# A change to a kernel

A Trainium2 kernel in raw Bass. Each change is traced through the code before it is run; then its result is given, and at the end why.

## The inputs

From the reference program:

~~~python
kernel_name = 'mk_gnn_preln_d4_gnn_r8_ad1e23'
~~~

The reference program's inputs, by name, type and shape:

~~~text
x: float32 [6250, 128]
src: int32 [106250]
dst: int32 [106250]
edge_attr_128: float32 [106250, 128]
edge_attr_16: float32 [106250, 16]
edge_attr_32: float32 [106250, 32]
edge_weight: float32 [106250]
L0_gnn_w_in: float32 [128, 64]
L0_gnn_b_in: float32 [64]
L0_gnn_w_f1: float32 [32, 64]
L0_gnn_b_f1: float32 [64]
L0_gnn_w_f2: float32 [64, 64]
L0_gnn_b_f2: float32 [64]
L0_gnn_w_o1: float32 [64, 128]
L0_gnn_b_o1: float32 [128]
L0_gnn_w_o2: float32 [128, 128]
L0_gnn_b_o2: float32 [128]
L1_gnn_W: float32 [128, 128]
L1_gnn_b: float32 [128]
L2_gnn_Wq: float32 [128, 128]
L2_gnn_Wk: float32 [128, 128]
L2_gnn_Wv: float32 [128, 128]
L2_gnn_Wek: float32 [128, 128]
L2_gnn_Wev: float32 [128, 128]
L2_gnn_W_exp: float32 [8, 8]
L2_gnn_W_out: float32 [128, 128]
L3_gnn_We1: float32 [16, 256]
L3_gnn_be1: float32 [256]
L3_gnn_We2: float32 [256, 128]
L3_gnn_be2: float32 [128]
L3_gnn_eps: float32 [1]
L3_gnn_Wm1: float32 [128, 256]
L3_gnn_bm1: float32 [256]
L3_gnn_g1: float32 [256]
L3_gnn_b1: float32 [256]
L3_gnn_m1: float32 [256]
L3_gnn_v1: float32 [256]
L3_gnn_Wm2: float32 [256, 128]
L3_gnn_bm2: float32 [128]
L3_gnn_g2: float32 [128]
L3_gnn_b2: float32 [128]
L3_gnn_m2: float32 [128]
L3_gnn_v2: float32 [128]
~~~

## The kernel

This version passes the check below. Parts that the changes do not touch are left out, as marked.

~~~python
from contextlib import ExitStack
import concourse.bass as bass
from concourse import mybir
F32 = mybir.dt.float32
I32 = mybir.dt.int32
I16 = mybir.dt.int16
BF16 = mybir.dt.bfloat16
U8 = mybir.dt.uint8
ALU = mybir.AluOpType
ACT = mybir.ActivationFunctionType
AX_X = mybir.AxisListType.X
DVE = mybir.EngineType.DVE
PE = mybir.EngineType.PE
P = 128
N = 6250
E = 106250
D = 128
# ... lines 18 to 20 left out
G = 8
# ... lines 22 to 29 left out
NG2 = T2 // G
# ... lines 31 to 38 left out
H = 8
HD = D // H
# ... lines 41 to 48 left out
class Space:
# ... lines 50 to 57 left out
    def sb(self, name, shape, dt=F32):
        return self.ctx.enter_context(self.nc.sbuf_tensor(f"{self.tag}_{name}", shape, dt))
    def ps(self, name, shape, dt=F32):
        return self.ctx.enter_context(self.nc.psum_tensor(f"{self.tag}_{name}", shape, dt))
# ... lines 62 to 152 left out
def histograms(nc, K, Dr, A, s):
    NC = -(-T // P)
# ... lines 155 to 178 left out
    blk_row, blk_ready, weights, tiles_ready, tiles_hot, tiles_read = (s.sem(n) for n in ("blk_row", "blk", "weights", "tiles", "tiles_hot", "tiles_read"))
    summed, chain, off_done, root, zeroed, by_tile_ready, turned_ps, turned_ready = (
        s.sem(n) for n in ("summed", "chain", "off", "root", "zeroed", "by_tile", "turned_ps", "turned"))
# ... lines 182 to 187 left out
    with nc.Block() as block:
        @block.vector
        def _(dve):
# ... lines 191 to 195 left out
            nc.vector.tensor_sub(rel[:], K.dst_hi[:], p_big[:, 0:2, :].rearrange("p b n -> p (b n)")[:, 0:T]).then_inc(weights, 1)
            dve.wait_ge(weights, 1)
            nc.vector.tensor_mul(w[:, :, 1], K.ew[:], rel[:]).then_inc(weights, 1)
            dve.wait_ge(weights, 2)
            nc.vector.tensor_sub(w[:, :, 0], K.ew[:], w[:, :, 1]).then_inc(weights, 1)
            dve.wait_ge(weights, 3)
# ... lines 202 to 205 left out
            nc.vector.tensor_tensor(out=tile_hot[:, 0], in0=K.lane[:, 0:NB].unsqueeze(1).broadcast_to([P, NC, NB]),
                                    in1=tile_blk[:].unsqueeze(2).broadcast_to([P, NC, NB]), op=ALU.is_equal).then_inc(tiles_hot, 1)
# ... lines 208 to 210 left out
            with nc.vector.Fori(0, NG // 2) as i:
                for h in range(2):
# ... lines 213 to 217 left out
                    nc.vector.tensor_tensor(out=oh_lo[:, h], in0=K.lane16[:].unsqueeze(1).broadcast_to([P, G, P]),
                                            in1=K.src_lo16[:, cols].unsqueeze(2).broadcast_to([P, G, P]), op=ALU.is_equal).then_inc(src_hot, 1)
                    nc.vector.tensor_tensor(out=d_lo[:, h, 0:G // 2], in0=K.lane16[:].unsqueeze(1).broadcast_to([P, G // 2, P]),
                                            in1=K.dst_lo16[:, half].unsqueeze(2).broadcast_to([P, G // 2, P]), op=ALU.is_equal).then_inc(dst_hot, 1)
            dve.wait_ge(summed, 1)
# ... lines 223 to 228 left out
            nc.vector.tensor_scalar(room[:], tiles_i[:, 1:2], float(P), None, ALU.mult).then_inc(order, 1)
# ... lines 230 to 240 left out
            for k in range(2):
                nc.vector.tensor_scalar(spread[:, k, :], K.ident[0:NB, 0:NB], edge[:, k:k + 1], None, ALU.mult).then_inc(order, 1)
# ... lines 243 to 272 left out
        def _(pe):
# ... lines 274 to 299 left out
            pe.sem_inc(summed, 1)
# ... lines 301 to 321 left out
        def _(sp):
            sp.dma_start(Dr.by_src0[EP:EP2, :].rearrange("(t p) f -> p t f", p=P), K.pad_row[:].unsqueeze(1).broadcast_to([P, T2 - T, XR])).then_inc(wiped, 16)
# ... lines 324 to 330 left out
        def _(act):
# ... lines 332 to 340 left out
            def keep(g, h):
                act.wait_ge(free, g + 3)
                nc.scalar.copy(parts[:, bass.ds(g * G, G), :].rearrange("p t k -> p (t k)"), p_deg[:, h, 0:6 * G]).then_inc(deg_kept, 1)
# ... lines 344 to 351 left out
            for b in range(2, 4):
                last = min(4 * b + 4, 2 * NC)
                act.wait_ge(turned_ps, last)
                nc.scalar.copy(turned[:, 4 * b:last, :].rearrange("p k n -> p (k n)"), p_big[:, b, 0:(last - 4 * b) * P]).then_inc(turned_ready, 1)
            act.wait_ge(chain, 5)
            nc.scalar.activation(K.root[:], K.root[:], ACT.Sqrt).then_inc(root, 1)
def rows_of_ends(nc, K, Dr, s):
# ... lines 359 to 367 left out
    with nc.Block() as block:
# ... lines 369 to 384 left out
        def _(act):
            act.wait_ge(s_ready, 1)
            for c, n in chunks:
                nc.scalar.copy(turned_src[0:n, c, :], at(p_s, c, n)).then_inc(kept, 1)
# ... lines 389 to 443 left out
def nodes_before_filter(nc, K, Dr, s):
# ... lines 445 to 456 left out
    with nc.Block() as block:
# ... lines 458 to 464 left out
        def _(pe):
            def turn(i):
                pe.wait_ge(h_ready, i + 1)
                if i > 1:
                    pe.wait_ge(copied, i - 1)
                for r in range(R):
                    tr = nc.tensor.transpose(p_t[i % 2][:, r * D:(r + 1) * D], hs[:, i % 2, r, :], K.ident[:])
                tr.then_inc(turned, 1)
# ... lines 473 to 489 left out
        def _(dve):
            def copy(i):
                dve.wait_ge(turned, i + 1)
                if i > 1:
                    dve.wait_ge(projected, i - 1)
                nc.vector.tensor_copy(hT[:, i % 2], p_t[i % 2][:, 0:R * D]).then_inc(copied, 1)
# ... lines 496 to 501 left out
            nc.vector.tensor_tensor(out=bias[:], in0=K.b_f2[:].unsqueeze(1).broadcast_to([1, G, F0]),
                                    in1=p_b[0:1, 0:F0].unsqueeze(1).broadcast_to([1, G, F0]), op=ALU.add).then_inc(b_ready, 1)
# ... lines 504 to 507 left out
            for i in range(NI):
# ... lines 509 to 511 left out
                nc.vector.tensor_tensor(out=y[:], in0=p_y[i % 2][:, 0:R * F0].rearrange("p (r f) -> p r f", f=F0),
                                        in1=own[:].unsqueeze(1).broadcast_to([P, R, F0]), op=ALU.add).then_inc(y_ready, 1)
# ... lines 514 to 531 left out
def filter_edges(nc, K, Dr, A, s):
    L = 4
    C = G + 1
# ... lines 535 to 548 left out
    most, left = s.sb("place_most", [P, 2, NB, C], BF16), s.sb("place_left", [P, 2, NB, C], BF16)
    scrap, picked = s.sb("scrap", [P, G, P], BF16), s.sb("picked", [P, G, NB])
    before, among = s.sb("before", [P, 2, G]), s.sb("among", [P, 2, G])
# ... lines 552 to 563 left out
    (z_ready, sp_ready, w_ready, ws_ready, dhot_ready, hd_ready, hot_ready, loT_ready, new_ready, place_ready, first_ready,
     pos_ready, rows_ready, tick, chain, a_mag, a_exp, among_ready, picked_ready, before_ready, start16) = (
        s.sem(n) for n in ("z", "sp", "w", "ws", "dhot", "hd", "hot", "loT", "new", "place", "first", "pos", "rows",
# ... lines 567 to 569 left out
    with nc.Block() as block:
        @block.sync
        def _(sp_):
            def load(g, q):
# ... lines 574 to 577 left out
                nc.sync.dma_start(dst_b[:, q, :], Dr.dst16[:, edges].broadcast_to([P, GE])).then_inc(landed[q], 16)
                nc.sync.dma_start(src_b[:, q, :], Dr.src16[:, edges].broadcast_to([P, GE])).then_inc(landed[q], 16)
                nc.sync.dma_start(lo_b[:, q, :], Dr.lo16[:, edges].broadcast_to([P, GE])).then_inc(landed[q], 16)
# ... lines 581 to 600 left out
        def _(pe):
# ... lines 602 to 607 left out
            def filter_first(g, q, loads):
                pe.wait_ge(landed[q], loads * 96)
# ... lines 610 to 623 left out
            def targets(g, q, near_loads):
# ... lines 625 to 628 left out
                for j in range(G):
                    hot = dhot[:, q % 2, j * P:(j + 1) * P]
# ... lines 631 to 633 left out
            def group(g, q, near_loads, loads, last):
                h = q % 2
                pe.wait_ge(loT_ready, g + 1)
                pe.wait_ge(place_ready, g + 1)
                pe.wait_ge(picked_ready, g + 1)
                pe.sem_inc(tick, 1)
                for j in range(G):
                    to, of = p_first[:, j * NB:(j + 1) * NB], loT[:, h, j * P:(j + 1) * P]
                    nc.tensor.matmul(to, of, most[:, h, :, j], start=True, stop=False)
                    mm = nc.tensor.matmul(to, of, left[:, h, :, j], start=False, stop=True)
                mm.then_inc(first_ready, 1)
                if not last:
                    sources(g + 1, 1 - h)
                attributes(g, q, 0)
                targets(g, q, near_loads)
                attributes(g, q, 1)
                pe.wait_ge(sp_ready, g + 2)
                pe.wait_ge(ws_ready, g + 2)
                pe.sem_inc(tick, 1)
                nc.tensor.matmul(p_w[:].rearrange("p j c f -> p (j c f)"), ones16[0:F0, :], K.b_f2g[0:F0, :], start=True, stop=False, skip_group_check=True)
                for j in range(4):
                    mm = nc.tensor.matmul(p_w[:, j].rearrange("p c f -> p (c f)"), sp[:, j * P:(j + 1) * P], K.w_f2[:], start=False, stop=(j == 3), skip_group_check=True)
                mm.then_inc(w_ready, 2)
                if not last:
                    filter_first(g + 1, (q + 1) % L, loads)
# ... lines 659 to 666 left out
        def _(act):
# ... lines 668 to 679 left out
            def group(g, q, last, uses):
                h = q % 2
                for c in range(4):
                    if uses is not None and c % 2 == 0:
                        act.wait_ge(scattered[h][c // 2], uses * 16 * (G // 2))
                        act.sem_inc(tick, 1)
                    act.wait_ge(attr_ps, 4 * g + c + 1)
                    nc.scalar.copy(rows[:, h, 2 * c:2 * c + 2, 0:XM], p_attr[:, c % 2]).then_inc(attr_kept, 1)
                act.wait_ge(w_ready, 2 * g + 6)
                act.wait_ge(rows_ready, g + 1)
                act.sem_inc(tick, 1)
                for j in range(G):
                    ins = nc.scalar.activation(ws[:, h, j, :], p_w[:, j % 4, j // 4, :], ACT.Copy, scale=K.ew[:, bass.ds(g * G + j, 1)])
                ins.then_inc(ws_ready, 1)
                if not last:
                    softplus(g + 1, 1 - h)
# ... lines 696 to 705 left out
        def _(dve):
# ... lines 707 to 717 left out
            def source_hots(g, h):
# ... lines 719 to 721 left out
                nc.vector.tensor_tensor(out=oh_lo[:, h], in0=K.lane16[:].unsqueeze(1).broadcast_to([P, G, P]),
                                        in1=K.src_lo16[:, cols].unsqueeze(2).broadcast_to([P, G, P]), op=ALU.is_equal).then_inc(hot_ready, 1)
            def destination_hots(g, q, loads):
                dve.wait_ge(landed[q], loads * 96)
# ... lines 726 to 733 left out
            def places(g, h):
# ... lines 735 to 737 left out
                nc.vector.tensor_tensor_scan(out=place[:, h].rearrange("p n c -> p (n c)"), data0=carried[:].rearrange("p n c -> p (n c)"),
                                             data1=p_new[h].rearrange("p n c -> p (n c)"), initial=0.0,
                                             op0=ALU.mult, op1=ALU.add).then_inc(counted, 1)
# ... lines 741 to 743 left out
                nc.vector.tensor_tensor(out=left[:, h], in0=place[:, h], in1=most[:, h], op=ALU.subtract).then_inc(place_ready, 1)
# ... lines 745 to 749 left out
            def pick(g, h, first):
# ... lines 751 to 753 left out
                nc.vector.tensor_tensor(out=picked[:].rearrange("p j n -> p (j n)"), in0=p_first[:, 0:G * NB], in1=oh_hi[:, h].rearrange("p j n -> p (j n)"),
                                        op=ALU.mult).then_inc(picked_ready, 1)
# ... lines 756 to 775 left out
            def group(g, q, loads, uses, first, last):
                h = q % 2
                places(g, h)
                if not last:
                    source_hots(g + 1, 1 - h)
                    destination_hots(g + 1, (q + 1) % L, loads)
                    turned_hots(g + 1, (q + 1) % L)
                if not first:
                    products(g - 1, (q - 1) % L)
                neighbours(g, q)
                softplus(g, h)
                pick(g, h, first)
                count(g, h)
                positions(g, q, uses)
# ... lines 790 to 792 left out
            for q in range(L):
                group(q, q, 1 + (q + 1) // L, None, q == 0, False)
            with nc.vector.Fori(1, NG // L - 1) as i:
                for q in range(L):
                    group(i * L + q, q, i + 1 + (q + 1) // L, 2 * i - 1 + q // 2, False, False)
            for q in range(L):
                group(NG - L + q, q, NG // L, NG // 2 - 3 + q // 2, False, q == L - 1)
# ... lines 800 to 818 left out
def sum_by_source(nc, K, Dr, s):
    L = 4
    rows = s.sb("rows", [P, L, G, XR - XM])
    hot, hot8 = s.sb("hot", [P, L, G, P]), s.sb("hot8", [P, L, G, P], U8)
    none16 = s.sb("none16", [1, 512], BF16)
    p_sum = s.ps("p_sum", [F0, 2, G, P])
    landed = [s.sem(f"landed{q}") for q in range(L)]
    stored = [s.sem(f"stored{q}") for q in range(L)]
    hot_ready, summed, added, tick, noted, cleared, rel_ready, packed = (
        s.sem(n) for n in ("hot", "summed", "added", "tick", "noted", "cleared", "rel", "packed"))
    with nc.Block() as block:
        @block.sync
        def _(sp):
# ... lines 832 to 835 left out
            def again(g, q):
                sp.wait_ge(summed, g - L + 1)
# ... lines 838 to 847 left out
        def _(pool):
            def note(g, q, loads):
                pool.wait_ge(landed[q], loads * 16)
# ... lines 851 to 860 left out
        def _(act):
            def keep(g, q, loads):
                act.wait_ge(hot_ready, g + 1)
                act.wait_ge(stored[q], loads * 16)
                act.sem_inc(tick, 1)
                nc.scalar.copy(hot8[:, q].rearrange("p j n -> p (j n)"), hot[:, q].rearrange("p j n -> p (j n)")).then_inc(packed, 1)
# ... lines 867 to 878 left out
        def _(dve):
# ... lines 880 to 884 left out
            def hots(g, q):
# ... lines 886 to 889 left out
                nc.vector.tensor_tensor(out=hot[:, q], in0=K.lane[:].unsqueeze(1).broadcast_to([P, G, P]),
                                        in1=rel.unsqueeze(2).broadcast_to([P, G, P]), op=ALU.is_equal).then_inc(hot_ready, 1)
            def add(g, q):
                first = load_values(nc, DVE, K.srt_blk[0:1, bass.ds(g * G, 1)], NB)
                dve.wait_ge(summed, g + 1)
                dve.wait_ge(added, g + 2)
                window = K.acc[0:F0, bass.ds(first[0] * P, G * P)]
                nc.vector.tensor_tensor(out=window, in0=window, in1=p_sum[:, q % 2].rearrange("p j n -> p (j n)"), op=ALU.add).then_inc(added, 1)
# ... lines 898 to 901 left out
            full = (NG2 - 2) // L
            with nc.vector.Fori(0, full) as i:
# ... lines 904 to 906 left out
            for g in range(full * L, NG2):
# ... lines 908 to 911 left out
        def _(pe):
            pe.wait_ge(cleared, 1)
            def sums(g, q, loads):
                h = q % 2
                pe.wait_ge(landed[q], loads * 16)
                pe.sem_inc(tick, 1)
                slot = load_values(nc, PE, K.srt_slot[0:1, bass.ds(g * G, G)], G - 1)
                pe.wait_ge(hot_ready, g + 1)
                pe.wait_ge(added, g + 1)
                for b in range(2):
                    nc.tensor.matmul(p_sum[:, h, 4 * b:4 * b + 4, :].rearrange("p j n -> p (j n)"), none16[0:1, 0:F0], none16[0:1, :], start=True, stop=False, skip_group_check=True)
                for j in range(G):
                    mm = nc.tensor.matmul(p_sum[:, h, bass.ds(slot[j], 1), :].rearrange("p a n -> p (a n)"), rows[:, q, j, 0:F0], hot[:, q, j, :],
                                          start=False, stop=False, skip_group_check=True)
                mm.then_inc(summed, 1)
# ... lines 927 to 931 left out
def sorted_row(nc, K, Dr, s):
    NC, LAST = TP // P, T2 - TP + P
    turned, turned16 = s.sb("turned", [P, NC, P]), s.sb("turned16", [P, NC, P], BF16)
    last, gap, gap16 = s.sb("last", [P, NC + 1]), s.sb("gap", [P, NC, P]), s.sb("gap16", [P, NC, P], BF16)
    down, wrap, end16 = s.sb("down", [P, P]), s.sb("wrap", [P, P]), s.sb("end16", [1, 8], BF16)
    p_t = s.ps("p_t", [P, 2, -(-TP // 512), 512])
    p_first, p_prev = s.ps("p_first", [P, 1024]), s.ps("p_prev", [P, 512])
    t_ready, c_ready, f_ready, stored, made, prev_ready, gap_ready = (s.sem(n) for n in ("t", "c", "f", "stored", "made", "prev", "gap"))
    with nc.Block() as block:
        @block.tensor
        def _(pe):
# ... lines 943 to 950 left out
            nc.tensor.matmul(p_prev[:, 0:NC], down[:], last[:, 1:NC + 1], start=True, stop=False)
            nc.tensor.matmul(p_prev[:, 0:NC], wrap[:], last[:, 0:NC], start=False, stop=True).then_inc(prev_ready, 1)
        @block.vector
        def _(dve):
# ... lines 955 to 958 left out
            nc.vector.memset(last[:, 0:1], -1.0).then_inc(made, 1)
            nc.vector.memset(end16[:], -FAR).then_inc(gap_ready, 1)
            for k, to in enumerate((turned, turned16)):
# ... lines 962 to 965 left out
                if k == 0:
                    dve.wait_ge(c_ready, -(-NC // 4))
                    nc.vector.tensor_copy(last[:, 1:NC + 1], turned[:, :, P - 1]).then_inc(made, 1)
# ... lines 969 to 974 left out
            nc.vector.tensor_scalar(gap16[:], gap[:], -FAR, None, ALU.mult).then_inc(gap_ready, 1)
# ... lines 976 to 986 left out
def nodes_after_filter(nc, K, s):
    C = R * P
    mag, re, ln, both = (s.sb(n, [D, 2, C]) for n in ("mag", "relu", "ln", "both"))
    bias = s.sb("bias", [P, D])
    p_u = [s.ps(f"p_u{h}", [D, 2, 512]) for h in range(2)]
    p_o = [s.ps(f"p_o{h}", [P, 1024]) for h in range(2)]
    b_ready, bias_kept, u_ready, mag_ready, re_ready, e_ready, ln_ready, both_ready, o_ready, biased, added = (
        s.sem(n) for n in ("b", "bias_kept", "u", "mag", "relu", "e", "ln", "both", "o", "biased", "added"))
    with nc.Block() as block:
# ... lines 996 to 1034 left out
        def _(dve):
# ... lines 1036 to 1046 left out
            nc.vector.tensor_tensor(out=x(0), in0=x(0), in1=bias[:].unsqueeze(1).broadcast_to([P, R, D]), op=ALU.add).then_inc(biased, 1)
            soft(0)
            for i in range(NI):
                if i < NI - 1:
                    nc.vector.tensor_tensor(out=x(i + 1), in0=x(i + 1), in1=bias[:].unsqueeze(1).broadcast_to([P, R, D]), op=ALU.add).then_inc(biased, 1)
# ... lines 1052 to 1060 left out
def nodes_before_gcn(nc, K, Dr, s):
    hs, dh = s.sb("h", [P, R, D]), s.sb("dh", [P, R, D])
    p_t = s.ps("p_t", [P, 1024])
    h_ready, x_ready, dh_ready, turned, kept, stored, tick = (s.sem(n) for n in ("h", "x", "dh", "t", "kept", "stored", "tick"))
    with nc.Block() as block:
# ... lines 1066 to 1071 left out
        def _(dve):
# ... lines 1073 to 1075 left out
            with nc.vector.Fori(0, NI) as i:
# ... lines 1077 to 1081 left out
                nc.vector.tensor_tensor(out=dh[:], in0=hs[:], in1=K.dinv[:, bass.ds(i * R, R)].unsqueeze(2).broadcast_to([P, R, D]), op=ALU.mult).then_inc(dh_ready, 1)
# ... lines 1083 to 1101 left out
def sum_by_target(nc, K, Dr, s):
    L = 4
    idx = s.sb("idx", [P, L, G], I32)
    rows = s.sb("rows", [P, L, G, D])
    hot = s.sb("hot", [P, 2, G, P])
    p_sum = s.ps("p_sum", [D, 2, 4, P])
# ... lines 1108 to 1110 left out
    hot_ready, summed, added, tick, idx_ready = (s.sem(n) for n in ("hot", "summed", "added", "tick", "idx"))
    with nc.Block() as block:
        @block.gpsimd
        def _(pool):
            def fetch(g, q, again):
                pool.wait_ge(idx_ready, g + 1)
                pool.sem_inc(tick, 1)
                if again:
                    pool.wait_ge(summed, 2 * (g - L) + 6)
# ... lines 1120 to 1128 left out
        def _(act):
            def numbers(g, q, again):
# ... lines 1131 to 1133 left out
                nc.scalar.copy(idx[:, q, :], K.src_i[:, bass.ds(g * G, G)]).then_inc(idx_ready, 1)
            def group(g, q, again, ahead):
                if ahead:
                    numbers(g + 3, (q + 3) % L, again)
            for q in range(3):
                numbers(q, q, None)
            for q in range(L):
                group(q, q, 1 if q else None, True)
            with nc.scalar.Fori(1, NG // L - 1) as i:
                for q in range(L):
                    group(i * L + q, q, i + (q + 3) // L, True)
            for q in range(L):
                group(NG - L + q, q, NG // L - 1 + (q + 3) // L, q == 0)
        @block.vector
        def _(dve):
            dve.sem_inc(added, G)
            def one_hot(g, h, j):
                to, weight = K.dst_f[:, bass.ds(g * G + j, 1)], K.ew[:, bass.ds(g * G + j, 1)]
                ins = nc.vector.tensor_scalar(hot[:, h, j, :], K.lane[:, 0:P], to, weight, ALU.is_equal, ALU.mult)
                if j % 4 == 3:
                    ins.then_inc(hot_ready, 1)
            def group(g, q, last):
                at = load_values(nc, DVE, K.dst_i[0:1, bass.ds(g * G, G)], N)
                if not last:
                    dve.wait_ge(summed, 2 * g + 4)
                    dve.sem_inc(tick, 1)
                for j in range(G):
                    if not last:
                        one_hot(g + 1, (q + 1) % 2, j)
                    if j % 4 == 0:
                        dve.wait_ge(summed, 2 * g + j // 4 + 5)
                    dve.wait_ge(added, (g + 1) * G + j)
                    window = K.acc[:, bass.ds(at[j], P)]
                    nc.vector.tensor_tensor(out=window, in0=window, in1=p_sum[:, j // 4, j % 4, :], op=ALU.add).then_inc(added, 1)
            for j in range(G):
                one_hot(0, 0, j)
            with nc.vector.Fori(0, NG // L - 1) as i:
                for q in range(L):
                    group(i * L + q, q, False)
            for q in range(L):
                group(NG - L + q, q, q == L - 1)
        @block.tensor
        def _(pe):
            pe.sem_inc(summed, 4)
            with nc.tensor.Fori(0, NG // L) as i:
                for q in range(L):
                    g, h = i * L + q, q % 2
                    pe.wait_ge(fetched[q], (i + 1) * 16 * G + prior[q])
                    for c in range(2):
                        pe.wait_ge(hot_ready, 2 * g + c + 1)
                        pe.wait_ge(added, g * G + 4 * c + 4)
                        for j in range(4 * c, 4 * c + 4):
                            mm = nc.tensor.matmul(p_sum[:, c, j % 4, :], rows[:, q, j, :], hot[:, h, j, :], start=True, stop=True)
                        mm.then_inc(summed, 1)
def nodes_after_gcn(nc, K, s):
    C = R * P
    sums, t, z = s.sb("sums", [D, 2, C]), s.sb("t", [P, R, D]), s.sb("z", [P, R, D])
    p_o = [s.ps(f"p_o{h}", [P, 1024]) for h in range(2)]
    s_ready, o_ready, t_ready, z_ready, added = (s.sem(n) for n in ("s", "o", "t", "z", "added"))
    with nc.Block() as block:
        @block.scalar
        def _(act):
            for i in range(NI):
                if i > 1:
                    act.wait_ge(o_ready, i - 1)
                nc.scalar.copy(sums[:, i % 2], K.acc[:, i * C:(i + 1) * C]).then_inc(s_ready, 1)
# ... lines 1200 to 1209 left out
        def _(dve):
            for i in range(NI):
# ... lines 1212 to 1215 left out
                nc.vector.tensor_tensor(out=t[:], in0=p_o[i % 2][:, 0:C].rearrange("p (r d) -> p r d", d=D),
                                        in1=K.dinv[:, i * R:(i + 1) * R].unsqueeze(2).broadcast_to([P, R, D]), op=ALU.mult).then_inc(t_ready, 1)
# ... lines 1218 to 1221 left out
                nc.vector.tensor_tensor(out=z[:], in0=t[:], in1=K.b1[:].unsqueeze(1).broadcast_to([P, R, D]), op=ALU.add).then_inc(z_ready, 1)
# ... lines 1223 to 1226 left out
def nodes_before_attention(nc, K, Dr, s):
    hs, hT, rest = s.sb("h", [P, 2, R, D]), s.sb("hT", [P, 2, R, D]), s.sb("rest", [P, 4, D])
    kv = s.sb("kv", [P, 2, 4, 2 * D])
    p_t, p_q, p_kv = s.ps("p_t", [P, 1024]), s.ps("p_q", [P, 2, 4, D]), s.ps("p_kv", [P, 2, 2, 2, 2 * D])
# ... lines 1231 to 1233 left out
    with nc.Block() as block:
        @block.scalar
        def _(act):
            def keep(i):
                for c, (r, n) in enumerate(parts):
# ... lines 1239 to 1241 left out
                    nc.scalar.copy(kv[:, c, 0:n, :].rearrange("p n f -> p (n f)"), p_kv[:, c].rearrange("p b n f -> p (b n f)")[:, 0:n * 2 * D]).then_inc(kv_kept, 1)
# ... lines 1243 to 1250 left out
        def _(pe):
            def turn(i):
                pe.wait_ge(h_ready, i + 1)
                if i:
                    pe.wait_ge(copied, i)
                for r in range(R):
                    tr = nc.tensor.transpose(p_t[:, r * P:(r + 1) * P], hs[:, i % 2, r, :], K.ident[:])
                tr.then_inc(turned, 1)
# ... lines 1259 to 1268 left out
            turn(0)
            for i in range(NI):
                if i < NI - 1:
                    turn(i + 1)
                project(i)
        @block.vector
        def _(dve):
            def copy(i):
                dve.wait_ge(turned, i + 1)
                if i > 1:
                    dve.wait_ge(made, 2 * i - 2)
                nc.vector.tensor_copy(hT[:, i % 2].rearrange("p r d -> p (r d)"), p_t[:, 0:R * D]).then_inc(copied, 1)
            nc.vector.memset(K.q[:, NB:NB + 1, :, :], 0.0)
            copy(0)
            for i in range(NI):
                if i < NI - 1:
                    copy(i + 1)
# ... lines 1286 to 1297 left out
def attention_edges(nc, K, Dr, s):
    L = 4
    C = G // 2
# ... lines 1301 to 1305 left out
    score = s.sb("score", [P, 2, G * H])
    scoreT, logit = s.sb("scoreT", [G * H, 2, P]), s.sb("logit", [G * H, 2, P])
    p_q, p_l = s.ps("p_q", [P, 2, 2, C, D]), s.ps("p_l", [G * H, 4, P])
# ... lines 1309 to 1312 left out
    full = NG2 // L
# ... lines 1314 to 1318 left out
    with nc.Block() as block:
        @block.sync
        def _(sp):
            def load(g, q):
                nc.sync.dma_start(ekv[:, q], Dr.by_src0[bass.ds(g * GE, GE), 0:XM].rearrange("(j p) f -> p j f", p=P)).then_inc(landed[q], 16)
                nc.sync.dma_start(src_b[:, q, :], Dr.rel16[:, bass.ds(g * GE, GE)].broadcast_to([P, GE])).then_inc(landed[q], 16)
            def group(g, q, last):
                sp.wait_ge(kv_ready, 2 * g + 2)
                sp.sem_inc(tick, 1)
                nc.sync.dma_start(Dr.v2[bass.ds(g * GE, GE), :].rearrange("(j p) f -> p j f", p=P), kv[:, q, :, D:2 * D]).then_inc(v_stored[q], 16)
                if not last:
                    sp.wait_ge(shot_ready, g + 1)
                    sp.sem_inc(tick, 1)
                    load(g + L, q)
            for q in range(L):
                load(q, q)
            with nc.sync.Fori(0, full - 1) as i:
                for q in range(L):
                    group(i * L + q, q, False)
            for g in range(full * L - L, NG2):
                group(g, g % L, g + L >= NG2)
# ... lines 1340 to 1342 left out
        def _(pool):
# ... lines 1344 to 1355 left out
            with nc.gpsimd.Fori(1, full) as i:
                for q in range(L):
                    fetch(i * L + q, q, i)
            for q in range(NG2 % L):
                fetch(full * L + q, q, full)
        @block.scalar
        def _(act):
# ... lines 1363 to 1366 left out
            def numbers(g, q, again):
# ... lines 1368 to 1370 left out
                nc.scalar.copy(idx[:, q, :], K.srt_dst[:, bass.ds(g * G, G)]).then_inc(idx_ready, 1)
            def scores(g, h):
                act.wait_ge(turned, g + 3)
                nc.scalar.copy(scoreT[:, h, :], p_l[:, 0, :]).then_inc(scoreT_ready, 1)
            def logits(g, h, stores):
                act.wait_ge(mixed, g + 1)
                act.wait_ge(l_stored[h], stores * 16 + 16)
                nc.scalar.copy(logit[:, h, :], p_l[:, 1, :]).then_inc(logit_ready, 1)
                act.wait_ge(logit_ready, g + 2)
                act.sem_inc(tick, 1)
                nc.scalar.dma_start(Dr.logit[bass.ds(g * G * H, G * H), :], logit[:, h, :]).then_inc(l_stored[h], 16)
            def group(g, q, stores, again, ahead):
                h = q % 2
                if ahead:
                    numbers(g + 3, (q + 3) % L, again)
                if stores is not None:
                    scores(g - 1, 1 - h)
                    logits(g - 1, 1 - h, stores)
            for q in range(3):
                numbers(q, q, None)
            for q in range(L):
                group(q, q, (q - 1) // 2 if q else None, 1 if q else None, True)
            with nc.scalar.Fori(1, full - 1) as i:
                for q in range(L):
                    group(i * L + q, q, 2 * i + (q + 1) // 2 - 1, i + (q + 3) // L, True)
            for g in range(full * L - L, NG2):
                group(g, g % L, (g - 1) // 2, (g + 3) // L, g + 3 < NG2)
# ... lines 1398 to 1402 left out
        def _(dve):
            dve.sem_inc(prod_ready, 4)
            def one_hots(g, q, loads):
                dve.wait_ge(landed[q], loads * 32)
# ... lines 1407 to 1409 left out
            def group(g, q, i, last):
                h = q % 2
                if not last:
                    one_hots(g + 1, (q + 1) % L, i + 1 + (q + 1) // L)
                dve.wait_ge(fetched[q], (i + 1) * 16 * G + prior[q])
                dve.sem_inc(tick, 1)
                for c in range(2):
                    both = kv[:, q, C * c:C * c + C, :]
                    nc.vector.tensor_tensor(out=both, in0=both, in1=ekv[:, q, C * c:C * c + C, :], op=ALU.add).then_inc(kv_ready, 1)
                for c in range(2):
                    dve.wait_ge(kv_ready, 2 * g + c + 1)
                    dve.wait_ge(q_ready, 2 * g + c + 3)
                    dve.sem_inc(tick, 1)
                    nc.vector.tensor_tensor(out=prod[:, h, C * c:C * c + C, :], in0=p_q[:, h, c], in1=kv[:, q, C * c:C * c + C, 0:D], op=ALU.mult).then_inc(prod_ready, 1)
                dve.wait_ge(prod_ready, 2 * g + 6)
                dve.wait_ge(turned, g + 1)
                nc.vector.tensor_reduce(out=score[:, h, :], in_=prod[:, h].rearrange("p j (h d) -> p (j h) d", d=HD), axis=AX_X, op=ALU.add).then_inc(score_ready, 1)
            one_hots(0, 0, 1)
            with nc.vector.Fori(0, full - 1) as i:
                for q in range(L):
                    group(i * L + q, q, i, False)
            for g in range(full * L - L, NG2):
                group(g, g % L, g // L, g == NG2 - 1)
# ... lines 1433 to 1469 left out
def softmax_weights(nc, K, Dr, s):
    CH = P // H
# ... lines 1472 to 1481 left out
    p_row, p_col = s.ps("p_row", [1, 4, P]), s.ps("p_col", [P, 512])
# ... lines 1483 to 1487 left out
    def of_head(tile, h, first, n):
        return tile[h::H, first:first + n].rearrange("c (t e) -> c t e", e=P)
    def in_tiles(rows, h, first, n):
        return rows.rearrange("(c t h) e -> h c t e", h=H, c=CH)[h][:, first // P:(first + n) // P, :]
    with nc.Block() as block:
        @block.sync
        def _(sp):
            for h in range(H):
                nc.sync.dma_start(gap[h::H, 0:M], Dr.gap16[:, 0:EP2].rearrange("a (c m) -> (a c) m", c=CH)).then_inc(gap_landed, 16)
                nc.sync.dma_start(gap[h::H, M:M + 8],
                                  Dr.gap16[:, M:M + EP2].rearrange("a (c m) -> (a c) m", c=CH)[:, 0:8]).then_inc(gap_landed, 16)
            for k, (first, n) in enumerate(halves):
                for h in range(H // 2, H):
                    nc.sync.dma_start(of_head(a, h, first, n), in_tiles(Dr.logit, h, first, n)).then_inc(half_landed[k], 16)
            for k, (first, n) in enumerate(parts):
                sp.wait_ge(e_ready, k + 1)
                for h in range(H):
                    nc.sync.dma_start(in_tiles(Dr.expo, h, first, n), of_head(a, h, first, n)).then_inc(stored, 16)
            sp.wait_ge(stored, 16 * H * PARTS)
        @block.scalar
        def _(act):
            for k, (first, n) in enumerate(halves):
                for h in range(H // 2):
# ... lines 1511 to 1516 left out
        def _(dve):
            nc.vector.memset(run[:], 0.0).then_inc(runs, 1)
            dve.wait_ge(gap_landed, 32 * H)
# ... lines 1520 to 1524 left out
            dve.wait_ge(half_landed[0], 16 * H)
            nc.vector.tensor_tensor_scan(out=best[:, 0:HALF], data0=gap[:, 0:HALF], data1=a[:, 0:HALF], initial=-FAR, op0=ALU.add, op1=ALU.max).then_inc(forward, 1)
            dve.wait_ge(half_landed[1], 16 * H)
# ... lines 1528 to 1535 left out
            nc.vector.tensor_copy(row[:].rearrange("a k (h c) -> a k c h", c=CH), p_row[:].rearrange("a k (c h) -> a k c h", h=H)).then_inc(row_kept, 1)
# ... lines 1537 to 1540 left out
            for n, first in enumerate((0, 2)):
                nc.vector.tensor_copy(turned[:, n, :].rearrange("a (c h) -> a c h", h=H), run[:, n, first:first + P].rearrange("a (h c) -> a c h", c=CH)).then_inc(turned_ready, 1)
            dve.wait_ge(cols_ready, 2)
            nc.vector.tensor_copy(carry[:], p_col[:, 0:2]).then_inc(carried, 1)
            dve.wait_ge(carried, 1)
            for k, (first, n) in enumerate(parts):
                part = slice(first, first + n)
                for m, mask in enumerate((head, tail)):
                    nc.vector.scalar_tensor_tensor(out=best[:, part], in0=mask[:, part], scalar=carry[:, m:m + 1], in1=best[:, part], op0=ALU.add, op1=ALU.max).then_inc(best_ready, 1)
                    dve.wait_ge(best_ready, 2 * k + m + 1)
                nc.vector.tensor_sub(a[:, part], a[:, part], best[:, part]).then_inc(shifted, 1)
        @block.tensor
        def _(pe):
            pe.wait_ge(edges_ready, 4)
            for k in range(4):
                nc.tensor.transpose(p_row[0:1, k, :], edge[:, k:k + 1], K.ident[:]).then_inc(rows_ready, 1)
            pe.wait_ge(turned_ready, 2)
            for n in range(2):
                nc.tensor.transpose(p_col[:, n:n + 1], turned[0:1, n, :], K.ident[0:1, 0:1]).then_inc(cols_ready, 1)
def weighted_sums(nc, K, Dr, s):
    L = 4
    W = D + H
# ... lines 1563 to 1569 stand in the diff
    p_ex, p_all = s.ps("p_ex", [P, 2, 256]), s.ps("p_sum", [P, 2, Q, 512])
    p_sum = p_all[:, :, :, 0:3 * W].rearrange("p h c (s f) -> p h c s f", f=W)
    landed = [s.sem(f"landed{q}") for q in range(L)]
    hot_landed = [s.sem(f"hot{q}") for q in range(L)]
    t_ready, ex_ready, wv_ready, summed, added, tick, cleared, slots_ready, wiped, spread = (
        s.sem(n) for n in ("t", "ex", "wv", "summed", "added", "tick", "cleared", "slots", "wiped", "spread"))
    with nc.Block() as block:
        @block.sync
        def _(sp):
            def load(g, q):
                nc.sync.dma_start(vv[:, q], Dr.v2[bass.ds(g * GE, GE), :].rearrange("(j p) f -> p j f", p=P)).then_inc(landed[q], 16)
                nc.sync.dma_start(expT[:, q, :], Dr.expo[bass.ds(g * G * H, G * H), :]).then_inc(landed[q], 16)
                nc.sync.dma_start(hot8[:, q].rearrange("p j n -> p (j n)"), Dr.hots[bass.ds(g * P, P), :]).then_inc(hot_landed[q], 16)
            def again(g, q):
                sp.wait_ge(wv_ready, g - L + 1)
                sp.sem_inc(tick, 1)
                sp.wait_ge(spread, g - L + 1)
                sp.sem_inc(tick, 1)
                sp.wait_ge(t_ready, g - L + 1)
                sp.sem_inc(tick, 1)
                load(g, q)
            for q in range(L):
                load(q, q)
            with nc.sync.Fori(1, NG2 // L) as i:
                for q in range(L):
                    again(i * L + q, q)
            for q in range(NG2 % L):
                again(NG2 // L * L + q, q)
# ... lines 1598 to 1609 stand in the diff
            for q in range(NG2 % L):
# ... lines 1611 to 1620 stand in the diff
                act.sem_inc(tick, 1)
                nc.scalar.copy(hot[:, q % 2].rearrange("p j n -> p (j n)"), hot8[:, q].rearrange("p j n -> p (j n)")).then_inc(spread, 1)
# ... lines 1623 to 1648 stand in the diff
            nc.vector.memset(none[:], 0.0).then_inc(cleared, 1)
            blocks_of = K.srt_blk[:].rearrange("a (g j) -> a g j", j=G)
            for c, (o, n) in enumerate(parts):
                nc.vector.tensor_copy(firsts[:, :, c:c + 1], blocks_of[:, :, o:o + 1]).then_inc(slots_ready, 1)
            dve.wait_ge(slots_ready, Q)
            for c, (o, n) in enumerate(parts):
                nc.vector.tensor_tensor(out=slot_row[:, :, o:o + n], in0=blocks_of[:, :, o:o + n], in1=firsts[:, :, c:c + 1].broadcast_to([1, NG2, n]),
                                        op=ALU.subtract).then_inc(slots_ready, 1)
            def group(g, h):
                first = load_values(nc, DVE, firsts[0:1, bass.ds(g, 1), :].rearrange("a g c -> a (g c)"), NB)
                for c, (o, n) in enumerate(parts):
                    dve.wait_ge(summed, Q * g + c + 2 * Q + 1)
                    dve.sem_inc(tick, 1)
                    dve.wait_ge(added, Q * g + c + 2)
                    dve.sem_inc(tick, 1)
                    blocks = K.sums[:, bass.ds(first[c], n), :]
                    nc.vector.tensor_tensor(out=blocks, in0=blocks, in1=p_sum[:, h, c, 0:n], op=ALU.add).then_inc(added, 1)
            nc.vector.memset(K.sums[:], 0.0).then_inc(cleared, 1)
            dve.wait_ge(cleared, 2)
            with nc.vector.Fori(0, NG2 // 2) as i:
                for h in range(2):
                    group(i * 2 + h, h)
        @block.tensor
        def _(pe):
            pe.sem_inc(summed, 2 * Q)
            def turn(g, q, loads):
                pe.wait_ge(landed[q], loads * 32)
                pe.wait_ge(ex_ready, g + 1)
                pe.sem_inc(tick, 1)
                nc.tensor.transpose(p_ex[:, q % 2, 0:G * H], expT[:, q, :], K.ident[0:G * H, 0:G * H]).then_inc(t_ready, 1)
            def products(g, q):
                h = q % 2
                slot = load_values(nc, PE, slot_row[0:1, bass.ds(g, 1), :].rearrange("a g j -> a (g j)"), 2)
                pe.wait_ge(wv_ready, g + 1)
                pe.sem_inc(tick, 1)
                pe.wait_ge(spread, g + 1)
                pe.sem_inc(tick, 1)
                for c, (o, n) in enumerate(parts):
# ... lines 1687 to 1706 stand in the diff
    v, mean, diff, diffT = s.sb("v", [P, 2, R, D]), s.sb("mean", [P, R, D]), s.sb("diff", [P, R, D]), s.sb("diffT", [P, C])
    guard, rden = s.sb("guard", [P, NB, H]), s.sb("rden", [P, NB, H])
    p_t, p_o = s.ps("p_t", [P, 1024]), s.ps("p_o", [P, 1024])
    g_ready, r_ready, m_ready, diff_ready, turned, diffT_ready, o_ready, added, tick = (
        s.sem(n) for n in ("g", "r", "m", "diff", "turned", "diffT", "o", "added", "tick"))
    landed = [s.sem("landed0"), s.sem("landed1")]
    with nc.Block() as block:
        @block.sync
        def _(sp):
            table = Dr.kv.rearrange("(b p) f -> p b f", p=P)
            for i in range(NI):
                if i > 1:
                    sp.wait_ge(diff_ready, i - 1)
                nc.sync.dma_start(v[:, i % 2], table[:, i * R:(i + 1) * R, D:2 * D]).then_inc(landed[i % 2], 16)
        @block.vector
        def _(dve):
            nc.vector.tensor_scalar(guard[:], K.sums[:, 0:NB, D:D + H], 1e-30, None, ALU.max).then_inc(g_ready, 1)
            dve.wait_ge(g_ready, 1)
            nc.vector.reciprocal(rden[:], guard[:]).then_inc(r_ready, 1)
            dve.wait_ge(r_ready, 1)
            def differences(i):
# ... lines 1728 to 1731 left out
                nc.vector.tensor_tensor(out=mean[:].rearrange(heads, h=H), in0=K.sums[:, blocks, 0:D].rearrange(heads, h=H),
                                        in1=rden[:, blocks, :].unsqueeze(3).broadcast_to([P, R, H, HD]), op=ALU.mult).then_inc(m_ready, 1)
# ... lines 1734 to 1766 left out
        def _(act):
            for i in range(NI):
# ... lines 1769 to 1771 left out
                nc.scalar.copy(diffT[:], p_t[:, 0:C]).then_inc(diffT_ready, 1)
def nodes_before_gine(nc, K, Dr, s):
# ... lines 1774 to 1776 left out
    p_t, p_w, p_c = s.ps("p_t", [P, 1024]), s.ps("p_w", [P, 512]), s.ps("p_c", [P, 4, P])
    h_ready, tab_ready, turned, kept, stored, tick, w_ready, c_ready, blank, placed = (
        s.sem(n) for n in ("h", "tab", "t", "kept", "stored", "tick", "w", "c", "blank", "placed"))
    with nc.Block() as block:
# ... lines 1781 to 1807 left out
        def _(dve):
# ... lines 1809 to 1821 left out
            with nc.vector.Fori(0, NI) as i:
                dve.wait_ge(h_ready, i + 1)
                dve.wait_ge(stored, i * 16 + 16)
                nc.vector.tensor_tensor(out=tab[:], in0=hs[:], in1=bias[:].unsqueeze(1).broadcast_to([P, R, D]), op=ALU.add).then_inc(tab_ready, 1)
                dve.wait_ge(turned, i + 2)
                nc.vector.tensor_scalar(K.acc[:, in_step(i)], p_t[:, 0:R * P], own[:, 0:1], None, ALU.mult).then_inc(kept, 1)
# ... lines 1828 to 1840 left out
def sum_messages(nc, K, Dr, A, s):
    L = 4
# ... lines 1843 to 1845 left out
    hot = s.sb("hot", [P, 2, G, P])
    aT = s.sb("attrT", [P, L, P])
    p_sum = [s.ps(f"p_sum{h}", [D, 2, 4, P]) for h in range(2)]
    p_msg = [s.ps(f"p_msg{h}", [P, 2, 4, D]) for h in range(2)]
# ... lines 1850 to 1853 left out
    hot_ready, summed, added, tick, m_ready, pre_ready, msg_ready, idx_ready = (
        s.sem(n) for n in ("hot", "summed", "added", "tick", "m", "pre", "msg", "idx"))
    with nc.Block() as block:
# ... lines 1857 to 1883 left out
        def _(act):
            def numbers(g, q):
                nc.scalar.copy(idx[:, q, :], K.src_i[:, bass.ds(g * G, G)]).then_inc(idx_ready, 1)
            def group(g, q, fetches, ahead):
                if ahead:
                    act.wait_ge(fetched[q], fetches * 16 * G + prior[q])
                    act.sem_inc(tick, 1)
                    numbers(g + L, q)
                for c in range(2):
                    act.wait_ge(pre_ready, 2 * g + c + 5)
                    act.sem_inc(tick, 1)
                    part = msg[:, q % 2, 4 * c:4 * c + 4, :]
                    nc.scalar.activation(part, part, ACT.Relu).then_inc(msg_ready, 1)
            for q in range(L):
                numbers(q, q)
            with nc.scalar.Fori(0, NG // L - 1) as i:
                for q in range(L):
                    group(i * L + q, q, i + 1, True)
            for q in range(L):
                group(NG - L + q, q, NG // L, False)
        @block.vector
        def _(dve):
            def messages(g, q, fetches):
                dve.wait_ge(fetched[q], fetches * 16 * G + prior[q])
                dve.sem_inc(tick, 1)
                dve.wait_ge(summed, 2 * g + 2)
# ... lines 1910 to 1913 left out
            def one_hots(g, h):
                nc.vector.tensor_tensor(out=hot[:, h], in0=K.lane[:].unsqueeze(1).broadcast_to([P, G, P]),
                                        in1=K.dst_f[:, bass.ds(g * G, G)].unsqueeze(2).broadcast_to([P, G, P]), op=ALU.is_equal).then_inc(hot_ready, 1)
            def adds(g, h):
                at = load_values(nc, DVE, K.dst_i[0:1, bass.ds(g * G, G)], N)
                dve.wait_ge(summed, 2 * g + 6)
                dve.sem_inc(tick, 1)
                for j in range(G):
                    dve.wait_ge(added, (g + 2) * G + j)
                    place = K.acc[:, bass.ds(at[j], P)]
                    nc.vector.tensor_tensor(out=place, in0=place, in1=p_sum[h][:, j // 4, j % 4, :], op=ALU.add).then_inc(added, 1)
# ... lines 1925 to 1941 left out
        def _(pe):
            def projections(g, q, loads):
                pe.wait_ge(landed[q], loads * 16)
# ... lines 1945 to 1949 left out
            def sums(g, h):
# ... lines 1951 to 1953 left out
                for c in range(2):
                    pe.wait_ge(msg_ready, 2 * g + c + 1)
                    pe.sem_inc(tick, 1)
                    for j in range(4 * c, 4 * c + 4):
                        mm = nc.tensor.matmul(p_sum[h][:, c, j % 4, :], msg[:, h, j, :], hot[:, h, j, :], start=True, stop=True)
                    mm.then_inc(summed, 1)
            pe.sem_inc(summed, 4)
# ... lines 1961 to 1970 left out
def nodes_after_gine(nc, K, out, s):
# ... lines 1972 to 1978 left out
    p_u, p_o = s.ps("p_u", [P, 2, 2, 512]), s.ps("p_o", [P, 2, 512])
# ... lines 1980 to 1982 left out
    with nc.Block() as block:
        @block.vector
        def _(dve):
# ... lines 1986 to 2004 left out
            for i, (b, k) in enumerate(parts):
                h = i % 2
                dve.wait_ge(o_ready, i + 1)
                nc.vector.tensor_tensor(out=t[:, 0:k], in0=p_o[:, h, 0:k * D].rearrange("p (r d) -> p r d", d=D), in1=sc2[:].unsqueeze(1).broadcast_to([P, k, D]), op=ALU.mult).then_inc(t_ready, 1)
                dve.wait_ge(t_ready, i + 1)
                nc.vector.tensor_tensor(out=z[:, 0:k], in0=t[:, 0:k], in1=sh2[:].unsqueeze(1).broadcast_to([P, k, D]), op=ALU.add).then_inc(z_ready, 1)
# ... lines 2011 to 2059 left out
def build(nc, A, out):
# ... lines 2061 to 2065 left out
    Dr.gap16 = nc.dram_tensor("gap16", (1, EP2 + EP2 * H // P), BF16, kind=SCRATCH).ap()
# ... lines 2067 to 2071 left out
    Dr.logit = nc.dram_tensor("logit", (T2 * H, P), F32, kind=SCRATCH).ap()
    Dr.expo = nc.dram_tensor("expo", (T2 * H, P), F32, kind=SCRATCH).ap()
    Dr.table = nc.dram_tensor("table", (NR, D), F32, kind=SCRATCH).ap()
    with Space(nc, "k") as k:
# ... lines 2076 to 2082 left out
        K.base, K.mix = k.sb("base", [P, T2]), k.sb("mix", [G * H, G * H])
# ... lines 2084 to 2118 left out
        with Space(nc, "o") as o:
# ... lines 2120 to 2146 left out
            with Space(nc, "den") as d:
                K.sums = d.sb("sums", [P, NB + G // 2, D + H])
# ... lines 2149 to 2164 left out
def kernel(**inputs):
# ... lines 2166 to 2170 left out
    def edges(v, fill):
        return np.concatenate([v, np.full((EP - E,) + v.shape[1:], fill, v.dtype)])
# ... lines 2173 to 2185 left out
~~~

## The check

Each version is built for the chip and then run in the instruction-level simulator with its race detector on. The run must end, and the outputs must be finite and agree with the reference within bounds. A version can fail by a data race, a semaphore race, a deadlock, NaN or inf, wrong values, a read of memory that it has not written, or a refusal by the build. The simulator fills memory that was never written with NaN and refuses most reads of bytes that still belong to an earlier tile. The race detector takes semaphore waits and drains, with what follows from them, as order. Queue order serves between TensorE's matmuls and transposes, except in the row-tile case below; on another engine it does not order a compute instruction's write after an earlier compute instruction's read, whatever the distance. It also counts as data races, when nothing orders them, two engines on one PSUM bank and 32-partition quadrant, reads included; two matmuls from different row tiles of one tiling mode into one bank and quadrant; and two Pool instructions in which different Q7 cores both read or both write the same 16 partitions, the cores being counted from each operand's start partition. A wait on an engine's compute instruction covers its earlier compute instructions. Most reads of SBUF or PSUM bytes last written under another tensor's name are refused, padding included.

## Change 1, to the kernel above

~~~diff
--- before.py
+++ after.py
@@ -1563,7 +1563,7 @@
     parts = [(0, 3), (3, 3), (6, 2)]
     Q = len(parts)
     vv, expT = s.sb("vv", [P, L, G, D]), s.sb("expT", [G * H, L, P])
-    wv = s.sb("wv", [P, 2, G, W])
+    wv = s.sb("wv", [P, L, G, W])
     hot8, hot = s.sb("hot8", [P, L, G, P], U8), s.sb("hot", [P, 2, G, P])
     none = s.sb("none", [P, 3, W])
     firsts, slot_row = s.sb("firsts", [1, NG2, Q], I32), s.sb("slot_row", [1, NG2, G], I32)
@@ -1598,12 +1598,11 @@
         @block.gpsimd
         def _(pool):
             def weigh(g, q, loads):
-                h = q % 2
                 pool.wait_ge(landed[q], loads * 32)
-                pool.wait_ge(ex_ready, g + 2)
+                pool.wait_ge(ex_ready, g + 3)
                 pool.sem_inc(tick, 1)
-                nc.gpsimd.tensor_tensor(out=wv[:, h, :, 0:D].rearrange("p j (h d) -> p j h d", d=HD), in0=vv[:, q].rearrange("p j (h d) -> p j h d", d=HD),
-                                        in1=wv[:, h, :, D:W].unsqueeze(3).broadcast_to([P, G, H, HD]), op=ALU.mult).then_inc(wv_ready, 1)
+                nc.gpsimd.tensor_tensor(out=wv[:, q, :, 0:D].rearrange("p j (h d) -> p j h d", d=HD), in0=vv[:, q].rearrange("p j (h d) -> p j h d", d=HD),
+                                        in1=wv[:, q, :, D:W].unsqueeze(3).broadcast_to([P, G, H, HD]), op=ALU.mult).then_inc(wv_ready, 1)
             with nc.gpsimd.Fori(0, NG2 // L) as i:
                 for q in range(L):
                     weigh(i * L + q, q, i + 1)
@@ -1611,10 +1610,10 @@
                 weigh(NG2 // L * L + q, q, NG2 // L + 1)
         @block.scalar
         def _(act):
-            def weights(g, h):
+            def weights(g, q):
                 act.wait_ge(t_ready, g + 1)
-                act.wait_ge(summed, Q * g + Q)
-                nc.scalar.copy(wv[:, h, :, D:W], p_ex[:, h, 0:G * H].rearrange("p (j h) -> p j h", h=H)).then_inc(ex_ready, 1)
+                act.wait_ge(summed, Q * g)
+                nc.scalar.copy(wv[:, q, :, D:W], p_ex[:, q % 2, 0:G * H].rearrange("p (j h) -> p j h", h=H)).then_inc(ex_ready, 1)
             def one_hots(g, q, loads):
                 act.wait_ge(hot_landed[q], loads * 16)
                 act.wait_ge(summed, Q * g + Q)
@@ -1623,26 +1622,27 @@
             def wipe(h, c):
                 n = parts[c][1]
                 nc.scalar.copy(p_sum[:, h, c, 0:n], none[:, 0:n]).then_inc(wiped, 1)
-            def group(g, q, loads, last):
-                h = q % 2
-                if not last:
-                    weights(g + 1, 1 - h)
+            def group(g, q, loads, left):
+                if left > 1:
+                    weights(g + 2, (q + 2) % L)
+                if left:
                     one_hots(g + 1, (q + 1) % L, loads)
                     for c in range(Q):
                         act.wait_ge(added, Q * g + c + 3)
-                        wipe(h, c)
+                        wipe(q % 2, c)
             act.wait_ge(cleared, 1)
             for h in range(2):
                 for c in range(Q):
                     wipe(h, c)
             weights(0, 0)
+            weights(1, 1)
             one_hots(0, 0, 1)
-            full = (NG2 - 1) // L
+            full = (NG2 - 2) // L
             with nc.scalar.Fori(0, full) as i:
                 for q in range(L):
-                    group(i * L + q, q, i + 1 + (q + 1) // L, False)
+                    group(i * L + q, q, i + 1 + (q + 1) // L, 2)
             for g in range(full * L, NG2):
-                group(g, g % L, (g + 1) // L + 1, g == NG2 - 1)
+                group(g, g % L, (g + 1) // L + 1, NG2 - 1 - g)
         @block.vector
         def _(dve):
             dve.sem_inc(added, 2)
@@ -1687,20 +1687,21 @@
                     pe.wait_ge(wiped, Q * g + c + 1)
                     pe.sem_inc(tick, 1)
                     for j in range(o, o + n):
-                        mm = nc.tensor.matmul(p_sum[:, h, c, bass.ds(slot[j], 1), :].rearrange("p a f -> p (a f)"), hot[:, h, j, :], wv[:, h, j, :],
+                        mm = nc.tensor.matmul(p_sum[:, h, c, bass.ds(slot[j], 1), :].rearrange("p a f -> p (a f)"), hot[:, h, j, :], wv[:, q, j, :],
                                               start=False, stop=False, skip_group_check=True)
                     mm.then_inc(summed, 1)
-            pe.sem_inc(ex_ready, 1)
+            pe.sem_inc(ex_ready, 2)
             turn(0, 0, 1)
+            turn(1, 1, 1)
             pe.wait_ge(slots_ready, 2 * Q)
-            full = (NG2 - 1) // L
+            full = (NG2 - 2) // L
             with nc.tensor.Fori(0, full) as i:
                 for q in range(L):
-                    turn(i * L + q + 1, (q + 1) % L, i + 1 + (q + 1) // L)
+                    turn(i * L + q + 2, (q + 2) % L, i + 1 + (q + 2) // L)
                     products(i * L + q, q)
             for g in range(full * L, NG2):
-                if g + 1 < NG2:
-                    turn(g + 1, (g + 1) % L, (g + 1) // L + 1)
+                if g + 2 < NG2:
+                    turn(g + 2, (g + 2) % L, (g + 2) // L + 1)
                 products(g, g % L)
 def nodes_after_attention(nc, K, Dr, s):
     C = R * P
~~~

### Trace

1. The hunks in order:
   - `wv` goes from `[P, 2, G, W]` to `[P, L, G, W]`.
   - Pool `weigh` indexes `wv` by `q` and waits `ex_ready >= g + 3` instead of `g + 2`.
   - ACT `weights` writes `wv[:, q]`, reads `p_ex[:, q % 2]`, and waits `summed >= Q * g` instead of `Q * g + Q`.
   - ACT `group` takes `left` and runs `weights(g + 2)`. The prologue adds `weights(1, 1)`, and `full` becomes `(NG2 - 2) // L`.
   - PE `products` reads `wv[:, q]`. The initial `ex_ready` increment becomes 2, `turn(1, 1, 1)` is added, and the loops turn `g + 2`.

2. `wv` size: W = 136, G = 8, so a slot holds 8·136·4 = 4352 bytes per partition. Four slots take 17408 bytes, which is 8704 more than before. The live allocations held in `K` are partly left out, so the SBUF total cannot be formed. Nothing printed shows an overflow.

3. Can a `wv` slot be overwritten too early? Q = 3, and `pe.sem_inc(summed, 2 * Q)` starts `summed` at 6. `weights(4)` writes slot 0 after `summed >= 12`, which is 6 plus the six increments of `products(0)` and `products(1)`. `products(0)`, the slot's last reader, is therefore finished. It had waited `wv_ready >= 1`, so Pool's read in `weigh(0)` is finished too. In general `weights(g)` waits 3g = 6 + 3(g-2), which covers products through g-3, and the slot needs only g-4. Closed by `act.wait_ge(summed, Q * g)`.

4. Does Pool read fresh weights and write a free slot? `weigh(0)` waits `ex_ready >= 3`, which is 2 from PE and 1 from `weights(0)`. `weigh(5)` waits 8, which is 2 plus `weights(0..5)`. That also carries the slot's release from step 3. The operands are fp32 in SBUF, which is legal for Pool. PE reads `wv[:, q]` after `wv_ready >= g + 1`. This implies that both Pool's columns 0:D and ACT's columns D:W are written. Closed.

5. Loop and load counts.
   - In the Fori, g + 2 is at most 4·full + 1, and 4·full is at most NG2 - 2, so it is at most NG2 - 1.
   - At i = 0, q = 2, `turn(4, 0, 0 + 1 + 1)` waits for `landed[0] >= 64`. That is the second load of slot 0, two DMAs of 16 each per load.
   - The tail uses `(g + 2) // L + 1`. For g = 4 this turns group 6 with 2 loads, which agrees.
   - ACT runs `weights(g + 2)` only while `left > 1`, which is g + 2 <= NG2 - 1. This matches PE's `if g + 2 < NG2`. Both start with 0 and 1, so the counts agree.

6. Could the lookahead deadlock?
   - PE `turn(2)` waits `ex_ready >= 3`, so it needs `weights(0)`. That needs only `t_ready >= 1` and `summed >= 0`.
   - ACT `weights(2)` waits `t_ready >= 3` and `summed >= 6`, and the initial value 6 serves the latter.
   - `turn(4)` needs the reload of slot 0. That needs `wv_ready >= 1`, `spread >= 1` and `t_ready >= 1`, all from group 0.
   - In the middle, `weights(g + 2)` wants `summed >= 3g + 6`, which is products through g-1, while PE stands at or past `turn(g + 2)`, issued after them.
   - The wipes for `products(g-1)` were issued by ACT in `group(g-3)`.

   No cycle appears.

7. Is `p_ex` safe between PE and ACT by address? Its two halves alternate by `q % 2`. `turn(g)` waits `pe.wait_ge(ex_ready, g + 1)`. With the initial 2 this means `weights(g - 2)` is done, and that was the last read of the same half. The same bytes are protected: `turn(2)` follows `weights(0)`. By address, nothing overlaps.

8. Is `p_ex` safe by bank? `p_ex` is `s.ps("p_ex", [P, 2, 256])` in fp32, so a partition holds 2·256·4 = 2048 bytes. Half 0 starts at byte 0 and half 1 at byte 1024. Could the halves straddle a boundary? `p_all` has 512-column rows of which 3·136 = 408 columns are used, and matmuls address three-block areas in them. Those areas fit single banks if the tensors start on bank boundaries. A base shifted by 1024 would make 1024 + 1632 bytes cross one. So both halves of `p_ex` lie in one bank.

9. Which accesses of that bank may now overlap? The PE prologue issues:
   - `pe.sem_inc(ex_ready, 2)`
   - `turn(0, 0, 1)`
   - `turn(1, 1, 1)`

   `turn(1)` waits `landed[1] >= 32` and `ex_ready >= 2`. The value 2 is already there from PE's own increment, so no ACT instruction precedes it. ACT's `weights(0, 0)` waits `t_ready >= 1`, which only `turn(0)` has to supply. It then runs `nc.scalar.copy(wv[:, q, :, D:W], p_ex[:, q % 2, 0:G * H]...)`. The copy reads columns 0..63 on all 128 partitions, while `turn(1)` writes columns 256..319 on all 128 partitions. The bank and all four quadrants are the same. ACT's wait covers transposes up to the first only, and PE's wait covers no copy. Neither side orders the other.

10. Does another wait order the pair? ACT's remaining wait is `summed >= 0`, which is trivial. `cleared` comes from DVE before either instruction and says nothing about their mutual order. The `landed[1]` loads do not depend on ACT's copy either. Under the former offset of 1, `turn(1)` waiting for 2 required `weights(0)`, and that wait serialised the bank. The offset of 2 removes it.

11. Middle trip, g = 8. ACT `weights(10)` waits `t_ready >= 11` and `summed >= 30`, while PE `turn(11)` waits `ex_ready >= 12`, which is 2 plus `weights(0..9)`. Between `turn(10)` and `turn(11)` PE runs `products(8)`. Its waits are `wv_ready >= 9`, `spread >= 9`, and `wiped` up to 27, none of which needs `weights(10)`: `one_hots(8)` and the wipes for group 8 come earlier on ACT. The same bank pair is unordered again, and this recurs for as long as new groups are turned.

12. The Trainium skill's PSUM page says that TensorE writes and ScalarE reads collide by bank and quadrant, even at disjoint columns. The check counts this as a data race whether or not addresses overlap. The first unordered pair is `turn(1)` against `weights(0)`, present on every schedule as a missing order. The `wv` rotation, counts and progress hold. An SBUF overflow remains a small unformed risk. The forecast is a data race on the `p_ex` bank.

Verdict before the run: it fails with a data race (chance of passing: 4 in 100).

### Result

The version failed with a data race.

~~~text
PsumBankConflict: PSUM bank conflict (core 0): PE WRITE(sum2_p_ex) and the earlier Activation READ(sum2_p_ex) both use PSUM bank 0, partitions 0-31, and nothing orders them: the earlier instruction is Activation instruction #3280 and engine PE is only synchronized with Activation instructions through #3273.
Prior Instruction I-10920 : ACT TensorCopy wait:S[sum2_summed]>=0 out=[dt.float32@sum2_wv_set+128:[[4352, 128], [136, 8], [1, 8]]] in=[dt.float32@sum2_p_ex_set:[[512, 128], [1, 64]]]  update:S[sum2_ex]++1
Current Instruction I-11208 :  PE Matmult out=[dt.float32@sum2_p_ex_set+256:[[512, 128], [1, 64]]] in=[dt.float32@k_ident_set:[[128, 64], [1, 64]], dt.float32@sum2_expT_set+128:[[512, 64], [1, 128]]] start_tensor_calc=True stop_tensor_calc=True is_transpose=True tile_size=(64, 128) tile_position=(0, 0)  update:S[sum2_t]++1
~~~

## Trying a fix

Step 9 found this fault. Activation I-10920, `weights(0, 0)` waiting `sum2_summed >= 0`, reads `p_ex` half 0; PE I-11208 writes half 1 at offset 256, both in bank 0. Separate banks per half remove the overlap without restoring the serialising wait.

~~~diff
--- before.py
+++ after.py
@@ -1568,5 +1568,5 @@
     none = s.sb("none", [P, 3, W])
     firsts, slot_row = s.sb("firsts", [1, NG2, Q], I32), s.sb("slot_row", [1, NG2, G], I32)
-    p_ex, p_all = s.ps("p_ex", [P, 2, 256]), s.ps("p_sum", [P, 2, Q, 512])
+    p_ex, p_all = s.ps("p_ex", [P, 2, 512]), s.ps("p_sum", [P, 2, Q, 512])
     p_sum = p_all[:, :, :, 0:3 * W].rearrange("p h c (s f) -> p h c s f", f=W)
     landed = [s.sem(f"landed{q}") for q in range(L)]
~~~

Each half fills its own 2 KiB bank. Within a half, `turn(g)` waits for `weights(g - 2)` and `weights(g)` waits for `turn(g)`, so the bank is ordered. PSUM now takes two banks plus `p_all`'s six, exactly eight; `sum_messages` already fills 16 KiB, and `p_ex` sat at bank 0, so an outer PSUM tensor is unlikely. A fault hidden behind the first remains the main risk, a small one. Chance of passing: 92 in 100.

The patched version passed the check.

The pass confirms the separate banks and that the declared PSUM fits; the patched version was not run on a chip. The patch cures the fault and adds no order. It keeps the two-group lookahead and the four `wv` slots, at the price of one more bank, so `p_ex` and `p_all` take all eight. The remark before the run about outer PSUM tensors was an inference over left-out lines; the pass bears it out.

## Why change 1 failed

The deciding rule is that ScalarE and TensorE must not access one bank and 32-partition quadrant with nothing ordering them; the Trainium skill's PSUM page gives it. Before the change the initial credit was 1, so each `turn(g)` from g = 1 on waited for `weights(g - 1)`.

A chip would be harmed when the accesses overlap in time: that page reports a collision error and mostly wrong data for a colliding read.

The trace in hindsight. The forecast was right, and steps 8 and 9 decided it. One clause of step 10 is false: `cleared` precedes ACT's copy through `act.wait_ge(cleared, 1)`, but no printed wait puts it before PE's `turn(1)`. The conclusion stands, since `cleared` orders the pair in neither direction. The "only" in step 6 is also too strong: in ACT's queue `weights(0, 0)` stands behind `act.wait_ge(cleared, 1)`. DVE supplies that count without a wait on PE or ACT in this block, so no cycle follows.

The counts in steps 3, 4 and 11 hold: `weights(4)` waits 12 = 6 + 6, `weigh(5)` waits 8 = 2 + 6, and `turn(11)` waits 12 = 2 + 10. Step 8 inferred the placement of the tensors, and the message confirms one bank for both halves. Step 2 left the SBUF total open because allocations are left out. The patched version passes, which settles the space, the `wv` rotation and the absence of a deadlock in that version. The failing run stopped at its first pair, so it does not show the recurrence that step 11 traces.

To carry over. When a change removes or weakens a wait between two of TensorE, ScalarE and VectorE, as a larger initial credit does, check whether the PSUM accesses that it leaves unordered share a 2 KiB bank and a 32-partition quadrant. Disjoint columns are not enough.
